# A change to a kernel

A Trainium2 kernel in raw Bass. Each change is traced through the code before it is run; then its result is given, and at the end why.

## The inputs

From the reference program:

~~~python
kernel_name = 'mk_flamingo_gated_d2_seqx_r8_4b876e'
~~~

The reference program's inputs, by name, type and shape:

~~~text
x: float32 [16, 128, 128]
ctx_1024: float32 [16, 77, 128]
g_xattn: float32 [2]
g_ffn: float32 [2]
L0_xattn_W: float32 [128, 128]
L0_xattn_b: float32 [128]
L0_ffn_input_ids: int32 [2, 64]
L0_ffn_gate_w: float32 [16, 128]
L0_ffn_gate_b: float32 [16]
L0_ffn_w13: float32 [16, 128, 128]
L0_ffn_w2: float32 [16, 128, 64]
L0_ffn_w13_s: float32 [128, 128]
L0_ffn_w2_s: float32 [128, 64]
L1_xattn_Wq: float32 [128, 128]
L1_xattn_bq: float32 [128]
L1_xattn_Wk: float32 [128, 128]
L1_xattn_bk: float32 [128]
L1_xattn_Wv: float32 [128, 128]
L1_xattn_bv: float32 [128]
L1_xattn_Wo: float32 [128, 128]
L1_xattn_bo: float32 [128]
L1_ffn_router_w: float32 [8, 128]
L1_ffn_up_proj: float32 [8, 128, 256]
L1_ffn_down_proj: float32 [8, 128, 128]
~~~

## The kernel

This version passes the check below. Parts that the changes do not touch are left out, as marked.

~~~python
from contextlib import ExitStack
import concourse.bass as bass
from concourse import mybir
F32 = mybir.dt.float32
F32R = mybir.dt.float32r
ALU = mybir.AluOpType
ACT = mybir.ActivationFunctionType
AX = mybir.AxisListType.X
P = 128
NB = 16
S = 77
GB = 4
NG = NB // GB
GT = GB * P
# ... lines 15 to 27 left out
START = 1
# ... lines 29 to 50 left out
class Moe:
    def __init__(self, name, phase, experts, topk, units, shared, scale, x_base, lo_base, route_base):
        self.name, self.phase, self.E, self.K = name, phase, experts, topk
        self.units, self.shared, self.scale = units, shared, scale
        self.W = experts + 8 - topk
        self.x_base, self.lo_base, self.route_base = x_base, lo_base, route_base
def flamingo(nc, x, ctx, g_xattn, g_ffn, w0, b0, gate_w, gate_b, w13, w2, w13_s, w2_s,
             wq, bq, wk, bk, wv, bv, wo, bo, router_w, up, down, ident, vs_seed, out, comb_rows):
    with ExitStack() as stack:
        at = [16512]
        def sb(name, shape, dt=F32, offset=None):
            size = 4
            for n in shape[1:]:
                size *= n
            if offset is None:
                offset = at[0]
                at[0] += -(-size // 32) * 32
            place[name] = offset
            return nc.alloc_sbuf_tensor_at(name, shape, dt, offset=offset)
        place = {}
        def psum(name, shape=(P, 512)):
            return stack.enter_context(nc.psum_tensor(name, list(shape), F32))
        def sem(name):
            return stack.enter_context(nc.semaphore(name))
# ... lines 75 to 77 left out
        xf = sb("xf", [P, GT], F32, place["xl"])
        KS = sb("KS", [P, NB * HK], F32R)
        wraw = sb("wraw", [P, 4, P], F32, place["KS"])
        w13raw = sb("w13raw", [P, 17 * P], F32, place["KS"] + 16 * P)
        w2raw = sb("w2raw", [P, NB * 64 + 128], F32, place["KS"] + 16 * P + 4 * 17 * P)
# ... lines 83 to 85 left out
        UPH = sb("UPH", [P, 8 * 2 * P], F32R, place["WBH"])
        UPL = sb("UPL", [P, 8 * 2 * P], F32R, place["WBL"])
        W2T = sb("W2T", [P, 9, P])
        sg = sb("sg", [P, 2, GT])
        hb = sb("hb", [P, 2, GT])
        hs = sb("hs", [64, GT])
        PX = sb("PX", [P, 2, HK], F32, place["sg"])
        kr = sb("kr", [P, NHG, NB * S])
        QS = sb("QS", [P, NHG * GT], F32R, place["kr"])
        VX = sb("VX", [P, 2 * NC * P + 320], F32, place["kr"] + 4 * NHG * GT)
        CN = sb("CN", [P, NB, P])
        upraw = sb("upraw", [P, 8 * 2 * P], F32, place["CN"])
        cT = sb("cT", [P, NB * S])
        downw = sb("downw", [P, 8, P], F32, place["cT"])
        MT = sb("MT", [P, NB * S + 48])
        pt = sb("pt", [P, NC * P], F32, place["MT"])
        Vn = sb("Vn", [P, NB, P])
        bctx = sb("bctx", [1, NB * S])
        ct = sb("ct", [P, P], F32, place["bctx"])
        CR = sb("CR", [P, RING, GT], F32, place["CN"])
        RK = sb("RK", [P, NHG, 6, 32], F32R)
        RQ = sb("RQ", [P, NHG, 5, 32], F32R, None)
        I = sb("I", [P, P])
        xn = sb("xn", [P, GT])
        WX = sb("WX", [P, 3, P])
        WQH = sb("WQH", [P, P], F32R)
        WQL = sb("WQL", [P, P], F32R)
        W0 = sb("W0", [P, P])
        graw = sb("graw", [24, P])
        GW = sb("GW", [P, 48], F32R)
        kf = sb("kf", [P, GS], F32, place["sg"])
        kh = sb("kh", [P, GS], F32R, place["sg"] + 1 * 1280)
        kl = sb("kl", [P, GS], F32R, place["sg"] + 2 * 1280)
        PA = sb("PA", [P, GS], F32, place["sg"] + 3 * 1280)
        ptA = sb("ptA", [S, GT], F32, place["sg"] + 4 * 1280)
        qf = sb("qf", [P, GT], F32, place["W2T"])
        qh = sb("qh", [P, GT], F32R, place["W2T"] + 4 * GT)
        qf0 = sb("qf0", [P, GT], F32, place["MT"])
        qh0 = sb("qh0", [P, GT], F32R, place["MT"] + 4 * GT)
# ... lines 125 to 130 stand in the diff
        mask4 = sb("mask4", [P, HG])
        ones = sb("ones", [1, P])
        cols = sb("cols", [P, 4])
        tg = sb("tg", [P, 4])
        mhalf = sb("mhalf", [P, GB])
        st = sb("st", [P, GB, 6])
        mv = sb("mv", [P, GB, 2])
        ve = sb("ve", [P, GB])
        rstd = sb("rstd", [P, GB])
        amax = sb("amax", [P, GB])
        asum = sb("asum", [P, 3, GB])
        cmx = sb("cmx", [P, NHG, HG])
        ql = sb("ql", [P, GT], F32R, place["bctx"] + 4 * GT)
        lgt = sb("lgt", [P, GB, 16])
# ... lines 145 to 156 left out
        bank = [psum(f"bank{i}") for i in range(5)]
        Ybank = psum("Ybank", (P, 2 * 512))
        Tb = psum("Tb")
        bC = [Ybank[:, 0:GT], Ybank[:, GT:2 * GT], bank[4], Tb]
        bOut = [bank[3], Ybank[:, GT:2 * GT]]
        bR0 = [Ybank[:, 0:GT], Tb[:]]
        bVn = [Ybank[:, 0:GT], Ybank[:, GT:2 * GT], bank[3], bank[4]]
        Gb, Ub, Eb = bank[0:2], bank[2:4], bank[4]
        in_id, in_ctx, in_x0, in_x, in_small, in_w, in_w0, in_b0, in_gw, in_col = map(sem, (
            "in_id", "in_ctx", "in_x0", "in_x", "in_small", "in_w", "in_w0", "in_b0", "in_gw", "in_col"))
        gw_hi = sem("gw_hi")
        in_w13, in_w2, in_up, in_seed, in_vs = map(sem, ("in_w13", "in_w2", "in_up", "in_seed", "in_vs"))
        built = sem("built")
        d_set = sem("d_set")
        tg_rdy = sem("tg_rdy")
        su_mm, su_a, su_d = map(sem, ("su_mm", "su_a", "su_d"))
        stats, aggr, var_rdy, rstd_rdy, xn_rdy, xnT, xh_rdy, xl_rdy, x_done = map(sem, (
            "stats", "aggr", "var_rdy", "rstd_rdy", "xn_rdy", "xnT", "xh_rdy", "xl_rdy", "x_done"))
        a_sc, a_max, a_exp, a_ptr, a_ptc, a_sum, a_rec, a_r, a_pv = map(sem, (
            "a_sc", "a_max", "a_exp", "a_ptr", "a_ptc", "a_sum", "a_rec", "a_r", "a_pv"))
        v_mm, v_done, k_mm, k_f, k_h, k_l, rk_mm, kr_done, ks_done = map(sem, (
            "v_mm", "v_done", "k_mm", "k_f", "k_h", "k_l", "rk_mm", "kr_done", "ks_done"))
        route = {n: sem("route_" + n) for n in (
            "mm", "add", "act", "tanh", "pair", "z", "score", "vals", "top", "keep", "rep", "msk", "w", "sum", "rec",
            "comb", "tr", "rdy")}
        rows_out = sem("rows_out")
        ring_in = [sem(f"ring_in{r}") for r in range(RING)]
        q_mm, q_f, q_h, q_l, qs_mm, qs_done, bo_add = map(sem, (
            "q_mm", "q_f", "q_h", "q_l", "qs_mm", "qs_done", "bo_add"))
# ... lines 186 to 192 stand in the diff
        mD = Moe("D", 3, 8, 2, 8, 0, 1.0, 8, 8, 4)
        for m in (mB, mD):
            m.g_done, m.u_done = sem(m.name + "_gate"), sem(m.name + "_up")
            m.dn, m.y_cp, m.y_tr = sem(m.name + "_down"), sem(m.name + "_y_copied"), sem(m.name + "_y_turned")
            m.s_done, m.t2 = sem(m.name + "_silu"), sem(m.name + "_gated")
            m.h_done = sem(m.name + "_hidden")
        mB.wh, mB.wl, mB.wd, mB.vals, mB.rep, mB.keep = WBH, WBL, W2T, valsB, repB, keepB
        mD.wh, mD.wl, mD.wd, mD.vals, mD.rep, mD.keep = UPH, UPL, downw, valsD, repD, keepD
        mB.gcol, mB.ucol = (lambda k: k * P), (lambda k: (8 + k) * P)
        mD.gcol, mD.ucol = (lambda k: 2 * k * P), (lambda k: (2 * k + 1) * P)
        mB.gw, mD.gw = 0, 32
        mB.per, mD.per = 2, 1
        mB.ring_in0, mD.ring_in0 = 0, 16 * mB.per * NG * mB.units // RING
        mB.tg, mD.tg = 2, 3
        passed = {e: sem(f"passed_{n}") for e, n in (
            (nc.vector, "dve"), (nc.tensor, "pe"), (nc.gpsimd, "pool"))}
        def wait_apart(eng, semaphore, value):
            eng.wait_ge(semaphore, value)
            eng.sem_inc(passed[eng], 1)
        def slot(g):
            return (g % 2) * GT
        def used(g, k):
            return not (isinstance(g, int) and g == 0 and k < 2)
        pieces = value_pieces()
        block = stack.enter_context(nc.Block())
        @block.sync
        def _(sp):
# ... lines 220 to 244 left out
            for h, c, row, key, n in pieces:
                col = c * VW + (h % UH - chunk_head(c)) * HD
                sp.dma_start(VS[row:row + n, :, col:col + HD],
                             Vn[key:key + n, :, h * HD:(h + 1) * HD]).then_inc(in_vs, 16)
            def weight_rows(m, g):
                sp.wait_ge(route["rdy"], m.route_base + g + 1)
                at = comb_rows[m.route_base + g]
                for t in range(GB):
                    sp.dma_start(at[0:m.E, t * P:(t + 1) * P], ct[32 * t:32 * t + m.E, :]).then_inc(rows_out, 16)
                sp.wait_ge(rows_out, 16 * GB * (m.route_base + g + 1))
                for k in range(m.units):
                    if m.units * g + k >= RING:
                        sp.wait_ge(m.h_done, START + m.units * g + k - RING + 1)
# ... lines 258 to 268 left out
            sp.wait_ge(mB.h_done, START + NG * mB.units)
# ... lines 270 to 273 left out
            for g in range(NG):
                weight_rows(mD, g)
            for g in range(NG):
                sp.wait_ge(x_done, START + mD.x_base + g + 1)
# ... lines 278 to 281 left out
        def _(pool):
# ... lines 283 to 299 left out
            def spread_keys(g, split_terms):
                for s in split_terms:
                    keys = kr[:, s, bass.ds(g * GS, GS)].rearrange("p (b k) -> p b k", b=GB)
                    dst = KS[:, bass.ds(g * (GB * HK), GB * HK)].rearrange(
# ... lines 304 to 332 left out
            def split_up(n):
                part = bass.ds(n * 512, 512)
                nc.gpsimd.tensor_copy(UPH[:, part], upraw[:, part]).then_inc(up_split, 1)
                wait_apart(pool, up_split, 2 * n + 1)
                nc.gpsimd.tensor_tensor(UPL[:, part], upraw[:, part], UPH[:, part].bitcast(F32),
                                        ALU.subtract).then_inc(up_split, 1)
            def add_bo(g):
                wait_apart(pool, xn_rdy, 2 * NG + g + 1)
                xg = X[:, bass.ds(g * GT, GT)].rearrange("p (b d) -> p b d", b=GB)
                nc.gpsimd.tensor_tensor(xg, xg, tgbo[:].unsqueeze(1).to_broadcast([P, GB, P]),
                                        ALU.add).then_inc(bo_add, 1)
            def norm_apply(n, g):
                wait_apart(pool, xnT, n - 1)
                rows = [xn[:].rearrange("p (b d) -> p b d", b=GB),
                        X[:, bass.ds(g * GT, GT)].rearrange("p (b d) -> p b d", b=GB)]
                nc.gpsimd.tensor_tensor(rows[0], rows[1], mv[:, :, 0:1].to_broadcast([P, GB, P]),
                                        ALU.subtract).then_inc(centred, 1)
                wait_apart(pool, centred, n - 2 * NG - 1)
                nc.gpsimd.tensor_tensor(rows[0], rows[0], rstd[:].unsqueeze(2).to_broadcast([P, GB, P]),
                                        ALU.mult).then_inc(xn_rdy, 1)
            def place_values(n, par, first=False):
                if not first:
                    wait_apart(pool, c_pv, START + n - 1)
                src = VS[:, bass.ds(n, 1), :].rearrange("p a (u j d) -> p (a u) j d", u=NU, j=CU)
# ... lines 357 to 367 left out
            def c_body(g, last):
                for t in range(GB):
# ... lines 370 to 375 left out
                    if t == GB - 1 and not last:
                        inv_std(2 * NG + 3 + g)
                        norm_apply(2 * NG + 3 + g, (g + 2) % NG)
            pool.wait_ge(in_seed, 32)
            pool.wait_ge(in_vs, 16 * len(pieces))
            place_values(0, 0, first=True)
            inv_std(2 * NG + 2)
            norm_apply(2 * NG + 2, 1)
            pool.wait_ge(mB.dn, START + NG * mB.units)
# ... lines 385 to 391 left out
        def _(pe):
            mm, tr = nc.tensor.matmul, nc.tensor.transpose
            for s in (rk_mm, a_ptr, a_pv, mB.dn, mD.dn, mB.y_tr, mD.y_tr, c_tr, c_pv, c_wo):
# ... lines 395 to 409 left out
            for g in range(NG):
                pe.wait_ge(su_a, g + 1)
                mm(bank[g][:, 0:GS], W0[:], cT[:, g * GS:(g + 1) * GS], start=True, stop=True).then_inc(su_mm, 1)
            pe.wait_ge(in_b0, 16)
            for g in range(NG):
# ... lines 415 to 419 left out
                mm(bC[g][0:1, 0:GS], cols[:, 0:1], cT[:, g * GS:(g + 1) * GS],
# ... lines 421 to 444 left out
            for g in range(NG):
# ... lines 446 to 448 left out
                for t in range(GB):
                    b = g * GB + t
                    i = mm(bVn[g][0:S, t * P:(t + 1) * P], cT[:, b * S:(b + 1) * S], WX[:, 1, :], start=True, stop=True)
                i.then_inc(v_mm, 1)
            bT, bK, bO, bV = bank[1], bank[2], bank[4], (bank[0], bank[3])
            def a_scores(g):
                pe.wait_ge(xh_rdy, g + 1)
                mm(Ybank[:, bass.ds(slot(g), GS)], ones[0:1, :], bctx[0:1, bass.ds(g * GS, GS)], start=True, stop=False,
                   skip_group_check=True)
                for t in range(GB):
                    i = mm(Ybank[:, bass.ds(slot(g) + t * S, S)], xf[:, t * P:(t + 1) * P],
                           MT[:, bass.ds(g * GS + t * S, S)], start=False, stop=t == GB - 1, skip_group_check=True)
                i.then_inc(a_sc, 1)
            def a_keys(g):
                mm(bK[:, 0:GS], WX[:, 0, :], cT[:, bass.ds(g * GS, GS)], start=True, stop=True).then_inc(k_mm, 1)
            def a_repeat(g, terms):
                if terms[0] == 0:
                    pe.wait_ge(k_l, g + 1)
                for s in terms:
                    pe.wait_ge(kr_done, START + NHG * g + max(0, s - 1))
                    mm(bV[s % 2][:, 0:GS], RK[:, s, 2:6, :].rearrange("p a b -> p (a b)"), kh[:], start=True, stop=False)
                    mm(bV[s % 2][:, 0:GS], RK[:, s, 0:4, :].rearrange("p a b -> p (a b)"), kl[:],
# ... lines 471 to 477 left out
            def a_mix(g):
                pe.wait_ge(a_ptc, START + g + 1)
                pe.wait_ge(x_done, START + g)
                for t in range(GB):
                    i = mm(bO[:, t * P:(t + 1) * P], ptA[:, t * P:(t + 1) * P],
                           CN[0:S, bass.ds(g * GB + t, 1), :].rearrange("p a d -> p (a d)"), start=True, stop=True)
# ... lines 484 to 499 left out
                a_keys(g + 1)
                a_repeat(g, (2, 3))
            def split3(dst, w, col, xs, inc):
                for n, (wp, xp) in enumerate(((w[0], xh), (w[0], xl), (w[1], xh))):
                    i = mm(dst, wp[:, col:col + P], xp[:, bass.ds(xs, GT)], start=n == 0, stop=n == 2)
                i.then_inc(inc, 1)
            def m_gate(m, g, k):
                split3(Gb[k % 2][:], (m.wh, m.wl), m.gcol(k), slot(g), m.g_done)
            def m_linear(m, g, k):
                split3(Ub[k % 2][:], (m.wh, m.wl), m.ucol(k), slot(g), m.u_done)
            def m_up(m, g, k, ring=True):
                if ring:
                    pe.wait_ge(m.t2, m.units * g + k - 1)
                if k == 0:
                    pe.wait_ge(xl_rdy, m.lo_base + g + 1)
# ... lines 515 to 532 stand in the diff
                for t in range(GB):
                    i = tr(to[:, t * P:(t + 1) * P], ysb[:, t * P:(t + 1) * P], I[:])
                i.then_inc(m.y_tr, 1)
            def m_logits(m, g):
                pe.wait_ge(xl_rdy, m.lo_base + g + 1)
                for t in range(GB):
                    at, own = slot(g) + t * P, 2 * m.E * t
                    mm(Tb[:, own:own + 2 * m.E], xh[:, at:at + P], GW[:, m.gw:m.gw + 2 * m.E], start=True, stop=False)
                    i = mm(Tb[:, own:own + m.E], xl[:, at:at + P], GW[:, m.gw:m.gw + m.E], start=False, stop=True)
                i.then_inc(route["mm"], 1)
            def m_route_T(m, g):
                pe.wait_ge(route["comb"], m.route_base + g + 1)
                tr(Tb[:, 0:P], comb[:].rearrange("p t e -> p (t e)"), I[:]).then_inc(route["tr"], 1)
            def m_body(m, g, nxt, then=None):
                more = nxt is not None and nxt[1] is m
                route_next = nxt is not None and nxt[1] is not None
                for k in range(m.units):
                    if k + 2 < m.units:
                        m_up(m, g, k + 2)
                    elif more:
                        m_up(m, g + 1, k + 2 - m.units)
                    if k == 0 and m.shared:
                        pe.wait_ge(x_done, START + m.x_base + g - 1)
                        split3(Eb[:], (m.wh, m.wl), 2 * m.units * P, slot(g), sh_up)
                    if k == 0 and nxt is not None:
                        norm_T(nxt[0])
                    if k == 1 and route_next:
                        m_logits(nxt[1], nxt[2])
# ... lines 561 to 568 stand in the diff
                        then(k)
            a_probs_T(0)
            a_keys(0)
            with pe.Fori(0, NG - 2) as g:
                a_body(g, True, True)
            a_body(NG - 2, True, True)
            m_logits(mB, 0)
            a_mix(NG - 1)
            a_repeat(NG - 1, range(NHG))
            m = mB
            pe.wait_ge(kr_done, START + NG * NHG)
            m_up(m, 0, 0, ring=False)
            m_route_T(m, 0)
            m_up(m, 0, 1, ring=False)
            pe.wait_ge(x_done, START + NG)
            m_body(m, 0, (NG + 2, m, 1))
            for g in range(1, NG - 1):
                m_body(m, g, (NG + g + 2, m, g + 1))
            bS3 = [bank[0], bank[1], bank[2], bank[0]]
            bP = [bank[4], Ybank[:, 0:GT], bank[4]]
            def c_query(g):
                pe.wait_ge(xl_rdy, NG + g + 1)
                for n, (wp, xp) in enumerate(((WQH, xh), (WQH, xl), (WQL, xh))):
                    i = mm(Tb[:], wp[:], xp[:, bass.ds(slot(g), GT)], start=n == 0, stop=n == 2)
                i.then_inc(q_mm, 1)
            def c_repeat(g, s):
# ... lines 595 to 597 left out
                mm(Tb[:], RQ[:, s, 1:5, :].rearrange("p a b -> p (a b)"), qh[:], start=True, stop=False)
                mm(Tb[:], RQ[:, s, 0:4, :].rearrange("p a b -> p (a b)"), ql[:],
                   start=False, stop=True).then_inc(qs_mm, 1)
            def c_repeat_first(s):
# ... lines 602 to 605 left out
                mm(bR0[s % 2], RQ[:, s, 1:5, :].rearrange("p a b -> p (a b)"), qh0[:], start=True, stop=False)
                mm(bR0[s % 2], RQ[:, s, 0:4, :].rearrange("p a b -> p (a b)"), ql[:],
                   start=False, stop=True).then_inc(qs_mm, 1)
            def c_scores(g, t, s, first=False):
# ... lines 610 to 619 left out
                mm(bS3[s][:, 0:HG * S], q, KS[:, bass.ds(n * HK + s * HG * S, HG * S)],
# ... lines 621 to 630 left out
            def c_mix(g, t, u, first):
# ... lines 632 to 639 left out
                for c in range(u * CU, (u + 1) * CU):
                    w = chunk_rows(c)
                    v = (t % 2 * NC + c) * P
                    i = mm(bOut[t % 2][:, u * P:(u + 1) * P], VX[0:w, v:v + P], pt[0:w, c * P:(c + 1) * P],
# ... lines 644 to 646 left out
            def c_project(g, t):
                n = GB * g + t
                pe.wait_ge(c_norm, START + n + 1)
                mm(bOut[t % 2][:, 2 * P:3 * P], OTs[:], WX[:, 2, :], start=True, stop=True).then_inc(c_wo, 1)
            def c_body(g, first, last):
                for t in range(GB):
# ... lines 653 to 655 left out
                    for s in range(3):
# ... lines 657 to 665 left out
                        if s == 2 and t == 1:
                            if not last:
                                c_query(g + 1)
                            else:
                                m_logits(mD, 0)
                        if s == 2 and end:
                            m_route_T(mD, 0)
                    if end:
# ... lines 674 to 676 left out
                        m_gate(mD, 0, 0)
                        m_linear(mD, 0, 0)
# ... lines 679 to 690 left out
                    if end:
                        m_gate(mD, 0, 1)
# ... lines 693 to 696 left out
            def c_ahead(k):
# ... lines 698 to 705 left out
                if k == mB.units - 1:
                    pe.wait_ge(ks_done, NG * NHG * HG)
                    pe.wait_ge(mB.h_done, START + mB.units * (NG - 1) + mB.units)
                    for s in range(3):
                        c_scores(0, 0, s, first=True)
            m_body(mB, NG - 1, (2 * NG + 1, None, 0), c_ahead)
# ... lines 712 to 718 left out
            m_linear(mD, 0, 1)
            c_project(NG - 1, GB - 1)
            m = mD
            m_body(m, 0, (3 * NG + 2, m, 1))
            for g in range(1, NG - 1):
                m_body(m, g, (3 * NG + g + 2, m, g + 1))
            m_body(m, NG - 1, None)
            m_turn(m, NG - 1, Eb)
        @block.scalar
        def _(act):
            A = nc.scalar.activation
            for s in (kr_done, a_ptc, c_ev, mB.y_cp, mD.y_cp):
# ... lines 731 to 734 left out
            for g in range(NG):
                act.wait_ge(su_mm, g + 1)
                A(cT[:, g * GS:(g + 1) * GS], bank[g][:, 0:GS], ACT.Copy).then_inc(su_a, 1)
            act.wait_ge(su_mm, 5)
            A(WQH[:], bank[4][:, 0:P], ACT.Copy).then_inc(su_a, 1)
            A(WX[:].rearrange("p a d -> p (a d)"), bank[4][:, P:4 * P], ACT.Copy).then_inc(su_a, 1)
            for g in range(NG):
                act.wait_ge(su_mm, 7 + g)
                A(MT[:, g * GS:(g + 1) * GS], bank[g][:, 0:GS], ACT.Copy).then_inc(su_a, 1)
            act.wait_ge(in_small, 16 * 5)
            A(tg[:], tg[:], ACT.Tanh).then_inc(tg_rdy, 1)
            act.wait_ge(in_col, 32)
            A(cols[:, 1:2], cols[:, 1:2], ACT.Copy, scale=QSCALE).then_inc(tg_rdy, 1)
            for n in range(5):
                act.wait_ge(su_mm, 15 + n)
                w = (min(17, 4 * n + 4) - 4 * n) * P
                A(WBH[:, 4 * n * P:4 * n * P + w], bank[n][:, 0:w], ACT.Copy).then_inc(su_a, 1)
            act.wait_ge(xnT, 1)
            A(xf[:], Tb[:], ACT.Copy).then_inc(xh_rdy, 1)
            for n in range(3):
                act.wait_ge(su_mm, 20 + n)
                w = min(9, 4 * n + 4) - 4 * n
                A(W2T[:, 4 * n:4 * n + w, :].rearrange("p a d -> p (a d)"), bank[n][:, 0:w * P],
                  ACT.Copy).then_inc(su_a, 1)
            def norm_hi(n, dst):
                act.wait_ge(xnT, n)
                A(dst, Tb[:], ACT.Copy).then_inc(xh_rdy, 1)
            norm_hi(2, xf[:])
            def a_exps(g):
                act.wait_ge(a_max, g + 1)
                act.wait_ge(a_ptr, START + g)
                for t in range(GB):
                    i = A(PA[:, t * S:(t + 1) * S], Ybank[:, bass.ds(slot(g) + t * S, S)], ACT.Exp,
                          bias=amax[:, t:t + 1])
                i.then_inc(a_exp, 1)
            def a_probs(g):
                act.wait_ge(a_ptr, START + g + 1)
                act.wait_ge(a_pv, START + g)
                A(ptA[:], bank[1][0:S, :], ACT.Copy).then_inc(a_ptc, 1)
            def a_body(g, nxt, more):
                act.wait_ge(k_mm, g + 1)
                A(kf[:], bank[2][:, 0:GS], ACT.Identity, bias=cols[:, 2:3]).then_inc(k_f, 1)
                act.wait_ge(k_f, g + 1)
                act.wait_ge(rk_mm, START + NHG * g)
                A(kh[:], kf[:], ACT.Copy).then_inc(k_h, 1)
# ... lines 780 to 783 left out
                for s in range(NHG):
                    act.wait_ge(rk_mm, START + NHG * g + s + 1)
                    A(kr[:, s, bass.ds(g * GS, GS)], bank[3 * (s % 2)][:, 0:GS], ACT.Copy).then_inc(kr_done, 1)
                    if s == 0 and nxt is not None:
                        norm_hi(g + 3, nxt)
                    if s == 1 and more:
                        a_probs(g + 1)
            def m_silu(m, g, k):
                act.wait_ge(m.g_done, m.units * g + k + 1)
                if used(g, k):
                    act.wait_ge(m.h_done, START + m.units * g + k - 1)
                A(sg[:, k % 2, :], Gb[k % 2][:], ACT.Silu).then_inc(m.s_done, 1)
            def m_route_act(m, g):
                if m is mB:
                    act.wait_ge(route["add"], g + 1)
                    A(score[:], lgt[:], ACT.Tanh, scale=0.5).then_inc(route["act"], 1)
            def m_route_tanh(m, g):
                if m is mD:
                    act.wait_ge(route["z"], g + 1)
                    A(score[:, :, 0:8], lgt[:, :, 0:8], ACT.Tanh, scale=0.5).then_inc(route["tanh"], 1)
            def m_route_copy(m, g, first=False):
                act.wait_ge(route["tr"], m.route_base + g + 1)
                if not first:
                    act.wait_ge(rows_out, 16 * GB * (m.route_base + g))
                A(ct[:], Tb[:, 0:P], ACT.Copy).then_inc(route["rdy"], 1)
            def m_y_copy(m, g):
                act.wait_ge(m.dn, START + m.units * (g + 1))
                act.wait_ge(m.y_tr, START + g)
                A(ysb[:], Ybank[:, bass.ds(slot(g), GT)], ACT.Identity, scale=tg[:, m.tg:m.tg + 1]).then_inc(m.y_cp, 1)
            def m_body(m, g, nxt, then=None, begun=0):
                for k in range(m.units):
                    if k >= begun:
                        m_silu(m, g, k)
                    if then:
                        then(k)
                    if k == 1 and used(g, 0):
                        m_y_copy(m, g - 1)
# ... lines 821 to 828 stand in the diff
                        m_route_act(nxt[1], nxt[2])
                    if nxt is not None and nxt[1] is not None and k == m.units - 3:
                        m_route_tanh(nxt[1], nxt[2])
                    if nxt is not None and nxt[1] is not None and k == m.units - 2:
                        m_route_copy(nxt[1], nxt[2])
            a_exps(0)
            a_probs(0)
            with act.Fori(0, NG - 2) as g:
                a_body(g, xf[:], True)
# ... lines 838 to 843 stand in the diff
            m_body(m, 0, (NG + 2, m, 1), begun=2)
            with act.Fori(1, NG - 1) as g:
                m_body(m, g, (NG + g + 2, m, g + 1))
            def c_query(g, to=qf):
                act.wait_ge(q_mm, g + 1)
                if to is qf:
                    act.wait_ge(q_l, g)
                A(to[:], Tb[:], ACT.Identity, bias=cols[:, 1:2], scale=QSCALE).then_inc(q_f, 1)
            def c_repeat(g, s, src=Tb):
                act.wait_ge(qs_mm, NHG * g + s + 1)
                A(QS[:, s * GT:(s + 1) * GT], src[:], ACT.Copy).then_inc(qs_done, 1)
            bSa = [bank[0], bank[1], bank[2], bank[0]]
            def c_exps(g, t, s, first=False):
                n = GB * g + t
                p = PX[:, t % 2, s * HG * S:(s + 1) * HG * S]
                if s in BIAS_EXP:
# ... lines 860 to 862 left out
                    for h in range(HG):
                        i = A(p[:, h * S:(h + 1) * S], bSa[s][:, h * S:(h + 1) * S], ACT.Exp,
                              bias=cmx[:, s, h:h + 1])
                else:
                    act.wait_ge(c_sub, len(SUB_EXP) * n + SUB_EXP.index(s) + 1)
                    i = A(p, p, ACT.Exp)
                i.then_inc(c_exp, 1)
            bPa = [bank[4], Ybank[:, 0:GT], bank[4]]
            def c_copy(g, t, r):
# ... lines 872 to 875 left out
                A(pt[:, 4 * r * P:4 * r * P + w], bPa[r][:, 0:w], ACT.Copy).then_inc(c_ev, 1)
            def c_sums(g, t):
                n = GB * g + t
                act.wait_ge(c_pv, START + n + 1)
                act.wait_ge(c_rs, START + n)
                A(sumT[0:UD, :], bOut[t % 2][UD:P, 0:P], ACT.Copy)
                A(sumT[UD:P, :], bOut[t % 2][0:UD, P:2 * P], ACT.Copy).then_inc(c_sum, 1)
            def c_body(g, first, last):
                for t in range(GB):
                    n1 = (g, t + 1) if t + 1 < GB else (g + 1, 0)
                    if t or not first:
                        c_sums(*((g, t - 1) if t else (g - 1, GB - 1)))
# ... lines 888 to 893 left out
                    if t == GB - 1 and last:
                        m_route_tanh(mD, 0)
                        m_route_copy(mD, 0)
# ... lines 897 to 901 left out
                    if t == 0:
                        norm_hi(2 * NG + 2 + g, xh[:, bass.ds(slot(g + 1), GT)])
            def c_ahead(k):
                if k == 4:
                    c_query(0, qf0)
                if k == 6:
                    act.wait_ge(ks_done, NG * NHG * HG)
                    c_repeat(0, 0, bR0[0])
                    c_repeat(0, 1, bR0[1])
                if k == 7:
                    c_repeat(0, 2, bR0[0])
                    c_repeat(0, 3, bR0[1])
            m_body(m, NG - 1, (2 * NG + 1, None, 0), c_ahead)
            m_y_copy(m, NG - 1)
            for s in range(NHG):
                c_exps(0, 0, s, first=True)
            c_body(0, True, False)
# ... lines 919 to 927 stand in the diff
                m_body(m, g, (3 * NG + g + 2, m, g + 1))
            m_body(m, NG - 1, None)
            m_y_copy(m, NG - 1)
        @block.vector
        def _(dve):
            V = nc.vector
            for s in (x_done, mB.h_done, mD.h_done, c_norm, c_fin, c_rs):
                dve.sem_inc(s, START)
            dve.wait_ge(in_id, 16)
            dve.wait_ge(built, 1)
            heads = I[:].rearrange("p (s r) -> p s r", s=NHG)
            for n in (2, 3):
                V.tensor_copy(RK[:, :, n, :], heads)
            for n in (1, 3):
# ... lines 942 to 944 left out
            def xt(g, t):
                return X[:, bass.ds(g * GT + t * P, P)]
            def norm_stats(n, g):
                for t in range(GB):
                    i = V.bn_stats(st[:, t, :], xt(g, t))
                i.then_inc(stats, 1)
                wait_apart(dve, stats, n)
                for t in range(GB):
                    i = V.bn_aggr(mv[:, t, :], st[:, t, :])
                i.then_inc(aggr, 1)
                dve.wait_ge(aggr, n)
                V.tensor_scalar(ve[:], mv[:, :, 1], EPS, None, ALU.add).then_inc(var_rdy, 1)
            def norm_apply(n, g, first=False):
                dve.wait_ge(rstd_rdy, n)
                if not first:
                    dve.wait_ge(xnT, n - 1)
                for t in range(GB):
                    i = V.tensor_scalar(xn[:, t * P:(t + 1) * P], xt(g, t), mv[:, t, 0:1], rstd[:, t:t + 1],
                                        ALU.subtract, ALU.mult)
                i.then_inc(xn_rdy, 1)
            def norm_lo(n, g):
                dve.wait_ge(xh_rdy, n)
                V.tensor_tensor(xl[:, bass.ds(slot(g), GT)], Tb[:], xh[:, bass.ds(slot(g), GT)].bitcast(F32),
                                ALU.subtract).then_inc(xl_rdy, 1)
            dve.wait_ge(in_x0, 16)
            norm_stats(1, 0)
            norm_apply(1, 0, first=True)
            dve.wait_ge(su_a, 6)
            V.tensor_tensor(WQL[:], bank[4][:, 0:P], WQH[:].bitcast(F32), ALU.subtract).then_inc(su_d, 1)
            dve.wait_ge(su_mm, 6)
            for m in (mB, mD):
# ... lines 976 to 978 left out
            for m in (mB, mD):
                i = V.tensor_tensor(GW[:, m.gw + m.E:m.gw + 2 * m.E], Tb[:, m.gw // 2:m.gw // 2 + m.E],
                                    GW[:, m.gw:m.gw + m.E].bitcast(F32), ALU.subtract)
# ... lines 982 to 985 left out
            for n in range(5):
# ... lines 987 to 989 left out
                V.tensor_tensor(WBL[:, c:c + w], bank[n][:, 0:w], WBH[:, c:c + w].bitcast(F32),
                                ALU.subtract).then_inc(su_d, 1)
            dve.wait_ge(in_x, 16 * (NG - 1))
            def values(g):
                dve.wait_ge(v_mm, g + 1)
                V.tensor_tensor(Vn[0:S, g * GB:(g + 1) * GB, :], bVn[g][0:S, :].rearrange("p (b d) -> p b d", b=GB),
                                bvr[0:S, :].unsqueeze(1).to_broadcast([S, GB, P]), ALU.add).then_inc(v_done, 1)
            norm_stats(2, 1)
# ... lines 998 to 1000 left out
            norm_apply(2, 1)
            def a_maxima(g):
                dve.wait_ge(a_sc, g + 1)
                sc = Ybank[:, bass.ds(slot(g), GS)].rearrange("p (t k) -> p t k", t=GB)
                V.tensor_reduce(amax[:], sc, AX, ALU.max, negate=True).then_inc(a_max, 1)
            def a_body(g, nxt, more, stats_of=None):
                dve.wait_ge(a_exp, g + 1)
                V.reduce_sum(asum[:, 0, :], PA[:].rearrange("p (t k) -> p t k", t=GB), AX).then_inc(a_sum, 1)
                if more and nxt is not None:
                    norm_apply(g + 3, nxt)
                    a_maxima(g + 1)
                dve.wait_ge(k_h, g + 1)
                V.tensor_tensor(kl[:], kf[:], kh[:].bitcast(F32), ALU.subtract).then_inc(k_l, 1)
# ... lines 1014 to 1017 left out
                if stats_of is not None:
                    norm_stats(g + 4, stats_of)
# ... lines 1020 to 1032 left out
            def route_add(m, g):
                n = m.route_base + g + 1
                dve.wait_ge(route["mm"], n)
                lg = Tb[:, 0:GB * 2 * m.E].rearrange("p (t u e) -> p t e u", t=GB, u=2)
                if m is mB:
# ... lines 1038 to 1040 left out
            def route_vals(m, g):
                if m is mB:
# ... lines 1043 to 1047 left out
            def route_top(m, g):
                n = m.route_base + g + 1
# ... lines 1050 to 1053 left out
            def route_pick(m, g):
                n = m.route_base + g + 1
                dve.wait_ge(route["top"], n)
                if m is mD:
                    V.reduce_sum(rsm[:, 0, :], top[:, :, 0:2], AX).then_inc(route["pair"], 1)
                V.tensor_copy(m.keep[:, :, 0:m.K], top[:, :, 0:m.K]).then_inc(route["keep"], 1)
                if m is mD:
                    dve.wait_ge(route["pair"], g + 1)
                    V.scalar_tensor_tensor(out=lgt[:, :, 0:8], in0=m.vals[:, :, 0:8], scalar=2.0,
                                           in1=rsm[:, 0, :].unsqueeze(2).to_broadcast([P, GB, 8]),
                                           op0=ALU.mult, op1=ALU.subtract).then_inc(route["z"], 1)
# ... lines 1065 to 1068 left out
            def route_weights(m, g):
                n = m.route_base + g + 1
# ... lines 1071 to 1073 left out
                if m is mD:
                    dve.wait_ge(route["tanh"], g + 1)
                    V.tensor_scalar(score[:, :, 0:E], score[:, :, 0:E], 0.5, 0.5, ALU.mult,
                                    ALU.add).then_inc(route["score"], 1)
                    dve.wait_ge(route["msk"], n)
                    dve.wait_ge(route["score"], n)
                    V.tensor_tensor(comb[:, :, 0:E], comb[:, :, 0:E], score[:, :, 0:E], ALU.mult).then_inc(route["comb"], 1)
                    return
                dve.wait_ge(route["msk"], n)
                V.tensor_tensor(comb[:, :, 0:E], comb[:, :, 0:E], score[:, :, 0:E], ALU.mult).then_inc(route["w"], 1)
                dve.wait_ge(route["w"], n)
                V.reduce_sum(rsm[:, 0, :], comb[:, :, 0:E], AX).then_inc(route["sum"], 1)
                dve.wait_ge(route["sum"], n)
                V.reciprocal(rsm[:, 1, :], rsm[:, 0, :]).then_inc(route["rec"], 1)
                dve.wait_ge(route["rec"], n)
# ... lines 1089 to 1098 stand in the diff
                    dve.wait_ge(m.dn, START + m.units * g + k - 1)
                V.tensor_tensor(hb[:, k % 2, :], sg[:, k % 2, :], CR[:, k % RING, :], ALU.mult).then_inc(m.h_done, 1)
            def m_update(m, g, src):
# ... lines 1102 to 1122 stand in the diff
                        route_add(nm, ng)
                    if nm is not None and k == 3:
                        route_vals(nm, ng)
                        route_top(nm, ng)
                    if nm is not None and k == 4:
# ... lines 1128 to 1135 stand in the diff
            values(2)
            values(3)
            dve.wait_ge(tg_rdy, 1)
            V.tensor_scalar(WX[:, 2, :], WX[:, 2, :], tg[:, 1:2], None, ALU.mult).then_inc(wo_rdy, 1)
            V.tensor_scalar(tgbo[:], tgbo[:], tg[:, 1:2], None, ALU.mult).then_inc(d_set, 1)
            norm_stats(3, 2)
            with dve.Fori(0, NG - 3) as g:
                a_body(g, g + 2, True, g + 3)
            dve.wait_ge(x_done, START + 1)
            a_body(NG - 3, NG - 1, True, 0)
            a_body(NG - 2, 0, True)
            norm_lo(NG + 1, 0)
# ... lines 1148 to 1154 stand in the diff
                dve.wait_ge(q_f, g + 1)
                dve.wait_ge(qs_mm, NHG * g)
                V.tensor_copy(high[:], whole[:]).then_inc(q_h, 1)
            def c_split_low(g, whole=qf, high=qh):
                dve.wait_ge(q_h, g + 1)
                V.tensor_tensor(ql[:], whole[:], high[:].bitcast(F32), ALU.subtract).then_inc(q_l, 1)
            bSd = [bank[0], bank[1], bank[2], bank[0]]
            def c_max(g, t, s):
                n = GB * g + t
                dve.wait_ge(c_sc, NHG * n + s + 1)
                V.tensor_reduce(cmx[:, s, :], bSd[s][:, 0:HG * S].rearrange("p (h k) -> p h k", h=HG), AX, ALU.max,
                                negate=True).then_inc(c_mx, 1)
            def c_center(g, t, s, first=False):
                n = GB * g + t
# ... lines 1169 to 1191 left out
            def c_body(g, first, last):
                for t in range(GB):
# ... lines 1194 to 1207 left out
                    if end:
                        route_weights(mD, 0)
# ... lines 1210 to 1213 left out
                    if t == GB - 1 and not last:
                        norm_stats(2 * NG + 3 + g, (g + 2) % NG)
# ... lines 1216 to 1221 left out
                    if t == 2 and last:
                        route_add(mD, 0)
                        route_top(mD, 0)
                        route_pick(mD, 0)
                    if t == 0 and first:
                        m_update(mB, NG - 1, Tb)
                    if end:
                        c_final(g, t - 1)
            def c_ahead(k):
                if k == 4:
                    c_split_high(0, qf0, qh0)
                    c_split_low(0, qf0, qh0)
                if k == mB.units:
                    for s in range(3):
# ... lines 1236 to 1255 stand in the diff
        'L0_ffn_w13', 'L0_ffn_w2', 'L0_ffn_w13_s', 'L0_ffn_w2_s', 'L1_xattn_Wq', 'L1_xattn_bq', 'L1_xattn_Wk',
        'L1_xattn_bk', 'L1_xattn_Wv', 'L1_xattn_bv', 'L1_xattn_Wo', 'L1_xattn_bo', 'L1_ffn_router_w',
        'L1_ffn_up_proj', 'L1_ffn_down_proj']
def kernel(**inputs):
    import numpy as _np
    import concourse.bacc as _bacc
    from concourse import mybir as _mybir
    from concourse.bass_utils import run_bass_kernel_spmd as _run
    seed = _np.zeros((P, NC * P), _np.float32)
    for h, c, row, _, n in value_pieces():
        ones = c * P + (1 - h // UH) * UD + h % UH * HD
        seed[row:row + n, ones:ones + HD] = 1.0
    consts = {'ident': _np.eye(P, dtype=_np.float32), 'vs_seed': seed}
    nc = _bacc.Bacc("TRN2", target_bir_lowering=False, num_devices=1)
# ... lines 1270 to 1279 left out
~~~

## The check

Each version is built for the chip and then run in the instruction-level simulator with its race detector on. The run must end, and the outputs must be finite and agree with the reference within bounds. A version can fail by a data race, a semaphore race, a deadlock, NaN or inf, wrong values, a read of memory that it has not written, or a refusal by the build. The simulator fills memory that was never written with NaN and refuses most reads of bytes that still belong to an earlier tile. The race detector takes semaphore waits and drains, with what follows from them, as order. Queue order serves between TensorE's matmuls and transposes, except in the row-tile case below; on another engine it does not order a compute instruction's write after an earlier compute instruction's read, whatever the distance. It also counts as data races, when nothing orders them, two engines on one PSUM bank and 32-partition quadrant, reads included; two matmuls from different row tiles of one tiling mode into one bank and quadrant; and two Pool instructions in which different Q7 cores both read or both write the same 16 partitions, the cores being counted from each operand's start partition. A wait on an engine's compute instruction covers its earlier compute instructions. Most reads of SBUF or PSUM bytes last written under another tensor's name are refused, padding included.

## Change 1, to the kernel above

~~~diff
--- before.py
+++ after.py
@@ -125,6 +125,8 @@
         sumT = sb("sumT", [P, P], F32, place["Vn"])
         recT = sb("recT", [P, P], F32, place["Vn"] + 4 * P)
         OTs = sb("OTs", [P, P], F32, place["Vn"] + 8 * P)
+        hst = sb("hst", [P, GT], F32R, place["Vn"] + 16 * P)
+        W2S = sb("W2S", [P, 2, P], F32R, place["Vn"] + 32 * P)
         bvr = sb("bvr", [P, P])
         tgbo = sb("tgbo", [P, P])
         gbr = sb("gbr", [P, 16])
@@ -186,7 +188,8 @@
         c_sc, c_mx, c_sub, c_exp, c_tr, c_ev, c_pv, c_sum, c_rs, c_norm, c_wo, c_fin = map(sem, (
             "c_sc", "c_mx", "c_sub", "c_exp", "c_tr", "c_ev", "c_pv", "c_sum", "c_rs", "c_norm", "c_wo", "c_fin"))
         vs_zero, vx_rdy, wo_rdy = sem("vs_zero"), sem("vx_rdy"), sem("wo_rdy")
-        sh_up, sh_silu, sh_hid = map(sem, ("sh_up", "sh_silu", "sh_hid"))
+        sh_up, sh_silu, sh_hid, sh_hi, sh_lo = map(sem, ("sh_up", "sh_silu", "sh_hid", "sh_hi", "sh_lo"))
+        w2s_hi, w2s_lo = sem("w2s_hi"), sem("w2s_lo")
         up_split, centred = sem("up_split"), sem("centred")
         stored = sem("stored")
         mB = Moe("B", 1, 16, 4, 8, 1, 2.5, 4, 0, 0)
@@ -515,18 +518,17 @@
                 m_gate(m, g, k)
                 m_linear(m, g, k)
             def m_down(m, g, k):
-                if k == m.units:
-                    wait_apart(pe, sh_hid, g + 1)
-                else:
-                    wait_apart(pe, m.h_done, START + m.units * g + k + 1)
+                wait_apart(pe, m.h_done, START + m.units * g + k + 1)
                 if k == 0:
                     pe.wait_ge(m.y_cp, START + g - 1)
-                rows = slice(0, 64) if k == m.units else slice(0, P)
-                rhs = hs[:] if k == m.units else hb[:, k % 2, :]
-                i = mm(Ybank[:, bass.ds(slot(g), GT)], m.wd[rows, k, :], rhs,
-                       start=k == 0, stop=k == m.units - 1, skip_group_check=True)
-                if k < m.units:
-                    i.then_inc(m.dn, 1)
+                mm(Ybank[:, bass.ds(slot(g), GT)], m.wd[:, k, :], hb[:, k % 2, :], start=k == 0,
+                   stop=k == m.units - 1, skip_group_check=True).then_inc(m.dn, 1)
+            def shared_down(g):
+                pe.wait_ge(w2s_lo, 1)
+                wait_apart(pe, sh_lo, g + 1)
+                for n in range(2):
+                    mm(Ybank[:, bass.ds(slot(g), GT)], W2S[:, n, :], hst[:], start=False, stop=False,
+                       skip_group_check=True)
             def m_turn(m, g, to):
                 pe.wait_ge(m.y_cp, START + g + 1)
                 pe.wait_ge(x_done, START + m.x_base + g)
@@ -561,8 +563,10 @@
                     if k == 5 and route_next:
                         m_route_T(nxt[1], nxt[2])
                     m_down(m, g, k)
+                    if k == 3 and m.shared:
+                        shared_down(g)
                     if k == 1 and m.shared:
-                        m_down(m, g, m.units)
+                        pe.wait_ge(sh_hid, g + 1)
                     if k == 1 and used(g, 0):
                         m_turn(m, g - 1, Eb)
                     if then:
@@ -821,8 +825,13 @@
                     if k == 2 and m.shared:
                         act.wait_ge(sh_up, g + 1)
                         if used(g, 0):
-                            act.wait_ge(m.dn, START + m.units * (g - 1) + 3)
+                            act.wait_ge(sh_lo, g)
                         A(hs[:], Eb[64:P, :], ACT.Silu).then_inc(sh_silu, 1)
+                    if k == 3 and m.shared:
+                        act.wait_ge(sh_hid, g + 1)
+                        if used(g, 0):
+                            act.wait_ge(m.dn, START + m.units * (g - 1) + 5)
+                        A(hst[0:64, :], hs[:], ACT.Copy).then_inc(sh_hi, 1)
                     if nxt is not None and k == 2:
                         norm_hi(nxt[0], xh[:, bass.ds(slot(nxt[2]), GT)])
                     if nxt is not None and nxt[1] is not None and k == 3:
@@ -838,6 +847,8 @@
             a_body(NG - 2, xh[:, 0:GT], True)
             a_body(NG - 1, None, False)
             m = mB
+            act.wait_ge(in_vs, 16 * len(pieces))
+            A(W2S[:, 0, :], W2T[:, 8, :], ACT.Copy).then_inc(w2s_hi, 1)
             m_silu(m, 0, 0)
             m_route_copy(m, 0, first=True)
             m_silu(m, 0, 1)
@@ -919,9 +930,9 @@
             with act.Fori(1, NG - 1) as g:
                 c_body(g, False, False)
             c_body(NG - 1, False, True)
-            c_sums(NG - 1, GB - 1)
             m_silu(mD, 0, 0)
             m_silu(mD, 0, 1)
+            c_sums(NG - 1, GB - 1)
             m = mD
             m_body(m, 0, (3 * NG + 2, m, 1), begun=2)
             with act.Fori(1, NG - 1) as g:
@@ -1089,10 +1100,11 @@
                 V.scalar_tensor_tensor(out=comb[:, :, 0:E], in0=comb[:, :, 0:E], scalar=m.scale,
                                        in1=rsm[:, 1, :].unsqueeze(2).to_broadcast([P, GB, E]),
                                        op0=ALU.mult, op1=ALU.mult).then_inc(route["comb"], 1)
-            def m_hidden(m, g, k):
+            def m_gated(m, g, k):
                 dve.wait_ge(m.s_done, m.units * g + k + 1)
                 dve.wait_ge(m.u_done, m.units * g + k + 1)
                 V.tensor_tensor(sg[:, k % 2, :], sg[:, k % 2, :], Ub[k % 2][:], ALU.mult).then_inc(m.t2, 1)
+            def m_weighted(m, g, k):
                 dve.wait_ge(m.t2, m.units * g + k + 1)
                 dve.wait_ge(ring_in[k % RING], 16 * m.per * (2 * g + k // RING) + m.ring_in0 + 16 * m.per)
                 if used(g, k):
@@ -1102,21 +1114,24 @@
                 dve.wait_ge(m.y_tr, START + g + 1)
                 xg = X[:, bass.ds(g * GT, GT)]
                 V.tensor_tensor(xg, src[:], xg, ALU.add).then_inc(x_done, 1)
-            def m_body(m, g, nxt, then=None, stats_of=None):
+            def m_body(m, g, nxt, then=None, stats_of=None, apply_next=True, begun=0):
                 for k in range(m.units):
-                    m_hidden(m, g, k)
+                    if k >= begun:
+                        m_gated(m, g, k)
+                    m_weighted(m, g, k)
                     if then:
                         then(k)
                     if k == 1 and m.shared:
                         dve.wait_ge(sh_silu, g + 1)
                         V.tensor_tensor(hs[:], hs[:], Eb[0:64, :], ALU.mult).then_inc(sh_hid, 1)
+                    if k == 2 and m.shared:
+                        dve.wait_ge(sh_hi, g + 1)
+                        V.tensor_tensor(hst[64:P, :], hs[:], hst[0:64, :].bitcast(F32), ALU.subtract).then_inc(sh_lo, 1)
                     if k == 2 and used(g, 0):
                         m_update(m, g - 1, Eb)
                     if nxt is None:
                         continue
                     n, nm, ng = nxt
-                    if k == 0:
-                        norm_apply(n, ng)
                     if k == 1:
                         norm_lo(n, ng)
                     if nm is not None and k == 2:
@@ -1128,8 +1143,10 @@
                         route_pick(nm, ng)
                     if nm is not None and k == 5:
                         route_weights(nm, ng)
-                    if stats_of is not None and k == m.units - 1:
+                    if stats_of is not None and k == m.units - 2:
                         norm_stats(n + 1, stats_of)
+                    if stats_of is not None and apply_next and k == m.units - 1:
+                        norm_apply(n + 1, stats_of)
                 if then:
                     then(m.units)
             a_maxima(0)
@@ -1148,7 +1165,12 @@
             a_body(NG - 1, None, False)
             norm_stats(NG + 2, 1)
             m = mB
-            m_body(m, 0, (NG + 2, m, 1), stats_of=2)
+            dve.wait_ge(w2s_hi, 1)
+            V.tensor_tensor(W2S[:, 1, :], W2T[:, 8, :], W2S[:, 0, :].bitcast(F32), ALU.subtract).then_inc(w2s_lo, 1)
+            m_gated(m, 0, 0)
+            norm_apply(NG + 2, 1)
+            m_gated(m, 0, 1)
+            m_body(m, 0, (NG + 2, m, 1), stats_of=2, begun=2)
             with dve.Fori(1, NG - 1) as g:
                 m_body(m, g, (NG + g + 2, m, g + 1), stats_of=(g + 2) % NG)
             def c_split_high(g, whole=qf, high=qh):
@@ -1236,20 +1258,23 @@
                         c_max(0, 0, s)
                         if s in SUB_EXP:
                             c_center(0, 0, s, first=True)
-            m_body(m, NG - 1, (2 * NG + 1, None, 0), c_ahead, stats_of=1)
+            m_body(m, NG - 1, (2 * NG + 1, None, 0), c_ahead, stats_of=1, apply_next=False)
             c_max(0, 0, 3)
             c_center(0, 0, 3, first=True)
             c_body(0, True, False)
             with dve.Fori(1, NG - 1) as g:
                 c_body(g, False, False)
             c_body(NG - 1, False, True)
+            norm_stats(3 * NG + 2, 1)
+            m = mD
+            m_gated(m, 0, 0)
             c_reciprocal(NG - 1, GB - 1)
             c_normalize(NG - 1, GB - 1)
             c_final(NG - 1, GB - 1)
-            norm_stats(3 * NG + 2, 1)
-            m = mD
+            norm_apply(3 * NG + 2, 1)
             for g in range(NG - 1):
-                m_body(m, g, (3 * NG + g + 2, m, g + 1), stats_of=g + 2 if g + 2 < NG else None)
+                m_body(m, g, (3 * NG + g + 2, m, g + 1), stats_of=g + 2 if g + 2 < NG else None,
+                       begun=0 if g else 1)
             m_body(m, NG - 1, None)
             m_update(m, NG - 1, Eb)
 _INS = ['x', 'ctx_1024', 'g_xattn', 'g_ffn', 'L0_xattn_W', 'L0_xattn_b', 'L0_ffn_gate_w', 'L0_ffn_gate_b',
~~~

### Trace

1. Hunks in order.
- SBUF: `hst` (Vn+2048 to Vn+4096) and `W2S` (Vn+4096 to Vn+5120) are laid over Vn.
- Semaphores `sh_hi, sh_lo, w2s_hi, w2s_lo` are added.
- PE: `m_down` loses its shared branch; `shared_down` issues two F32R matmuls into Ybank, after k=3; at k=1 a bare wait on `sh_hid` remains.
- ACT: the `hs` guard becomes `sh_lo`; at k=3 `hst[0:64]` is copied; `W2S[:, 0, :]` is copied before the first silu; the last `c_sums` moves behind two silus of D.
- DVE: `m_hidden` splits into `m_gated` and `m_weighted`; `hst[64:P]` is written at k=2; `norm_apply` leaves k=0 for the previous body's k=7, `norm_stats` goes to k=6.
- DVE: B and D get new openings, with some `m_gated` calls ahead of `norm_apply`.

2. Space and aliasing. Vn is 16*128*4 = 8192 bytes; sumT, recT and OTs end at 12*P = 1536. The new tensors end at 5120, so nothing overlaps. Is Vn still being read when W2S is written? `act.wait_ge(in_vs, 16 * len(pieces))` covers every DMA reading Vn. DVE writes `W2S[:, 1, :]` after `w2s_hi`, and hst follows later on the same chain.

3. W2S source. `W2T[:, 8, :]` is an ACT output read by ACT. The copy into it counts in `su_a`; PE must reuse bank[2] in `a_keys`, and ACT waits `k_mm` from there. The wait lines on PE for that reuse are left out. The product also needs partitions 64 to 127 of `W2T[:, 8, :]` to repeat the shared weights. `w2raw` has 128 columns for this block, and the copy covers 128 partitions; the loads that fill them are left out, so this stays open without a finding.

4. hst and hs turnover. `A(hst[0:64, :], hs[:], ...)` waits `sh_hid` g+1 and, for g=1, `m.dn` >= START+5, which is down k=4 of g=0, issued after `shared_down(0)`. The Trainium skill's TensorE page says matmuls complete in program order, so hst has been read by then. DVE's half waits `sh_hi`. The next silu into `hs` waits `sh_lo` g, which implies both reads, the ACT one through `sh_hi`. Closed.

5. Deadlock in the shared chain at g=0. PE k=1 waits `sh_hid` 1; that needs ACT k=2 (gate 2, issued by PE at k=0) and DVE k=1. DVE k=2 waits `sh_hi` 1, from ACT k=3, after silu 3; gate 3 is issued by PE at k=1 before its wait, on t2 >= 2. PE k=3 waits `sh_lo` 1 after that. No cycle. Eb is safe too: the wait on `sh_hid` stands before `m_turn(m, g - 1, Eb)`.

6. Legality. The DVE subtraction has both inputs at partition 0 and its output at 64, 64 partitions. The F32R pair uses K=128, N=512, one bank, start=False inside the group opened at k=0. Legal.

7. norm numbering. Before B: stats NG+2=6 of group 1, then apply 6. Body 0: stats 7 and apply 7 (group 2). Body 1: 8 (group 3). Body 2: 9 (group 0). Body 3: stats 10 (group 1), apply off, and the Pool does `norm_apply(2 * NG + 2, 1)`. Each apply waits the preceding `xnT`. mv is rewritten only after `wait_apart(dve, stats, n)`, which covers the earlier apply. Numbers agree.

8. What did the old place of `norm_apply` order? PE's `norm_T(nxt[0])` writes Tb (ACT's `norm_hi` reads Tb on `xnT`). Tb was last written by `m_route_T` and is read by ACT in `A(ct[:], Tb[:, 0:P], ACT.Copy).then_inc(route["rdy"], 1)`. Is that read ordered before `norm_T`? For g>=1: `m_up(m, g, 2)` waits t2 >= 8g+1, hence silu 0 of g, which ACT runs after its `m_route_copy` of the previous body. Closed for those bodies.

9. Same question at g=0 of B. ACT issues `m_silu(m, 0, 0)`, `m_route_copy(m, 0, first=True)`, `m_silu(m, 0, 1)`. Before the change, DVE ran all of `m_hidden(0,0)` first, including the wait on `ring_in[0]`. That ring DMA is issued after SP's `rows_out`, whose DMAs wait `route["rdy"]`. So `xn_rdy` 6 implied the Tb read was complete.

10. After the change DVE runs `m_gated(m, 0, 0)` (needs s_done 1 and u_done 1), then `norm_apply(NG + 2, 1)`. Neither touches ring_in or `rdy`; s_done 1 stands before the route copy on ACT. `norm_apply` adds only rstd_rdy 6 and xnT 5. `w2s_hi` is earlier on ACT as well.

11. PE side. After `m_route_T(m, 0)` come `m_up(m, 0, 1, ring=False)`, `pe.wait_ge(x_done, START + NG)`, then k=0: `m_up(m, 0, 2)` with t2 >= 1, `split3` on Eb with x_done START+3, then `norm_T(6)`. t2 = 1 is met by gated 0, so again only s_done 1. x_done START+4 belongs to phase A. None of the printed waits reaches `rdy` 1. The gated call that would imply it, `m_gated(m, 0, 1)` through s_done 2, comes after `norm_apply`, and PE asks for it only at k=1.

12. The body of `norm_T` is left out. It takes only n and serves every phase. On the printed lines, PE's write of Tb and ACT's read of Tb[:, 0:P] have no order. The Trainium skill's PSUM page makes a TensorE write and a ScalarE read in one bank and quadrant a collision.

13. D opening, briefly. ACT does `m_route_copy(mD, 0)` inside the last `c_body`, before `m_silu(mD, 0, 0)`; s_done therefore covers Tb there. sg overlaps only PX half 0 (4096 bytes against a half of 4*HK), whose n=14 reads are covered by the earlier `c_sums` on c_pv. `m_gated(mD, 0, 0)` uses bank[2], not bOut. No fault found.

14. Weighing. The hst and W2S chains close; the upper half of the shared weights could not be read and would be wrong values at worst. The fault met first is at B's opening: the transpose of norm 6 into Tb unordered with ACT's copy of the route rows into ct. The forecast is a data race on that PSUM bank, unless an unseen wait in `norm_T` orders it.

Verdict before the run: it fails with a data race (chance of passing: 27 in 100).

### Result

The version failed with a data race.

~~~text
PsumBankConflict: PSUM bank conflict (core 0): PE WRITE(Tb) and the earlier Activation READ(Tb) both use PSUM bank 7, partitions 0-31, and nothing orders them: the earlier instruction is Activation instruction #78 and engine PE is only synchronized with Activation instructions through #77.
Prior Instruction I-2986 : ACT Activation wait:S[route_tr]>=1 out=[dt.float32@ct_78_set:[[128, 128], [1, 128]]] in=[dt.float32@Tb_set:[[512, 128], [1, 128]], 0, 1, 0] func=ActivationFunctionType.Copy  update:S[route_rdy]++1
Current Instruction I-1182 :  PE Matmult wait:S[xn_rdy]>=6 out=[dt.float32@Tb_set:[[512, 128], [1, 128]]] in=[dt.float32@I_82_set:[[128, 128], [1, 128]], dt.float32@xn_83_set:[[512, 128], [1, 128]]] start_tensor_calc=True stop_tensor_calc=True is_transpose=True tile_size=(128, 128) tile_position=(0, 0) 
~~~

## Trying a fix

Steps 9 to 12 found it: I-1182, waiting only for `xn_rdy` 6, is the norm transpose into `Tb`, and I-2986, Activation #78, is the first `ct` copy; PE covers #77 only. PE needs `route["rdy"]` 1 before body 0, leaving the early `norm_apply` alone.

~~~diff
--- before.py
+++ after.py
@@ -586,4 +586,5 @@
             m_up(m, 0, 1, ring=False)
             pe.wait_ge(x_done, START + NG)
+            pe.wait_ge(route["rdy"], 1)
             m_body(m, 0, (NG + 2, m, 1))
             for g in range(1, NG - 1):
~~~

The `ct` copy raises `route["rdy"]` itself, so PE now starts body 0 after the read of `Tb`. The copy needs only `m_route_T` and gate 0, both issued before the new wait, so no cycle arises. The second increment follows the SP's `rows_out` chain after the first. What weighs against a pass is the unprinted load behind the upper half of `W2T[:, 8, :]` and any fault in the D opening that this one hid. Chance of passing: 77 in 100.

The patched version passed the check.

The pass confirms the missing order and shows no second fault in the simulator; the patched version was not run on a chip. It cures the fault. It gives up the overlap of the `ct` copy with `m_up(m, 0, 2)` and the `Eb` matmuls, which a wait directly before `norm_T` would keep. The forecast's "needs only" is false: `act.wait_ge(in_vs, 16 * len(pieces))` also stands before the copy on ACT.

## Why change 1 failed

The check supplies the deciding rule: a write and a read by two engines on one PSUM bank and quadrant need an order. Before the change, `norm_apply` followed all of `m_hidden` for k=0, and its `ring_in` wait led back through `rows_out` to `route["rdy"]`.

A chip could be harmed if the two overlap (not run): the PSUM page says a TensorE write colliding with a ScalarE read raises `PSUM_COLLISION` and mostly gives the reader wrong data.

The trace in hindsight. The forecast was right. Steps 9 to 11 decided it and hold: the `ring_in` wait no longer precedes `norm_apply`, and `s_done` 1 stands before the route copy. Step 12 rested on the left-out body of `norm_T`; the message settles that doubt, since it shows no order behind the copy at the transpose. Step 3's doubts about partitions 64 to 127 of `W2T[:, 8, :]` and about the reuse of bank[2] rested on left-out lines too. The patched version passes with those lines unchanged, so neither was a failure in the simulator.

To carry over. When an operation moves ahead of a wait on its engine, trace what its semaphore used to prove indirectly. Here `xn_rdy` had also guarded another engine's read of the shared PSUM bank.
